# Shared-expert second projection: one 512-column matmul for the high and low weight halves, with the two column halves added on the Vector engine

A Trainium2 kernel in raw Bass, reviewed for correctness before it was run.

## The reference

~~~python
import numpy as np
import jax
import jax.numpy as jnp
def _softmax(x, axis=-1):
    return jax.nn.softmax(x, axis=axis)
def _gelu(x):
    return jax.nn.gelu(x, approximate=True)
def _silu(x):
    return jax.nn.silu(x)
def _sigmoid(x):
    return jax.nn.sigmoid(x)
def _layernorm(x, axis=-1, eps=1e-05):
    m = jnp.mean(x, axis=axis, keepdims=True)
    v = jnp.var(x, axis=axis, keepdims=True)
    return (x - m) / jnp.sqrt(v + eps)
def _scatter_add(tgt, idx, src, axis=0):
    return tgt.at[idx].add(src)
def _segment_sum(src, seg, n):
    return jax.ops.segment_sum(src, seg, n)
kernel_name = 'mk_flamingo_gated_d1_seqx_r4_4e4fe0'
def setup_inputs(seed: int=0):
    np.random.seed(seed)
    _w = jnp.asarray
    def _rec_inputs():
        import jax
        import jax.numpy as jnp
        _rk = jax.random.key(seed)
        x = 7.22e-05 + 1 * jax.random.normal(jax.random.fold_in(_rk, 1), (2, 1024, 256), jnp.float32)
        _lenS = 1024 - jax.random.randint(jax.random.fold_in(_rk, 7), (2,), 0, max(1, 1024 // 4) + 1, jnp.int32)
        _lenS2 = 64 - jax.random.randint(jax.random.fold_in(_rk, 8), (2,), 0, max(1, 64 // 4) + 1, jnp.int32)
        _ctx_768P = jax.random.normal(jax.random.fold_in(_rk, 11), (2, 16, 192), jnp.float32)
        _ctx_768c = jax.random.dirichlet(jax.random.fold_in(_rk, 511), 0.3 * jnp.ones((16,), jnp.float32), (2, 64))
        _ctx_768t = jnp.einsum('bsk,bkd->bsd', _ctx_768c, _ctx_768P)
        _ctx_768t = _ctx_768t * jax.lax.rsqrt(jnp.mean(jnp.square(_ctx_768t)) + 1e-12) * 0.953939
        ctx_768 = -0.000191848 + 0.999787 * (_ctx_768t + 0.3 * jax.random.normal(jax.random.fold_in(_rk, 611), (2, 64, 192), jnp.float32))
        _g = jax.random.normal(jax.random.fold_in(_rk, 9001), (2, 1), jnp.float32)
        _g = jnp.sign(_g) * jnp.maximum(jnp.abs(_g), 1.0) + (_g == 0) * 1.0
        g_xattn = _g[0]
        g_ffn = _g[1]
        return (x, ctx_768, g_xattn, g_ffn)
    x, ctx_768, g_xattn, g_ffn = _rec_inputs()
    def _L0_xattn_setup():
        import jax, jax.numpy as jnp
        import numpy as np
        DIM = 256
        CTX_DIM = 192
        H = 16
        DH = 64
        INNER = H * DH
        EPS = 1e-05
        def layer_norm(x, gamma, beta):
            mu = jnp.mean(x, axis=-1, keepdims=True)
            var = jnp.mean(jnp.square(x - mu), axis=-1, keepdims=True)
            return (x - mu) * jax.lax.rsqrt(var + EPS) * gamma + beta
        key = jax.random.key(seed)
        ks = jax.random.split(key, 8)
        B, N, M = (4, 512, 512)
        x = jax.random.normal(ks[0], (B, N, DIM), dtype=jnp.float32)
        context = jax.random.normal(ks[1], (B, M, CTX_DIM), dtype=jnp.float32)
        g_x = jnp.ones((DIM,), jnp.float32)
        b_x = jnp.zeros((DIM,), jnp.float32)
        g_c = jnp.ones((CTX_DIM,), jnp.float32)
        b_c = jnp.zeros((CTX_DIM,), jnp.float32)
        Wq = jax.random.normal(ks[2], (DIM, INNER), dtype=jnp.float32) / np.sqrt(DIM)
        Wk = jax.random.normal(ks[3], (CTX_DIM, INNER), dtype=jnp.float32) / np.sqrt(CTX_DIM)
        Wv = jax.random.normal(ks[4], (CTX_DIM, INNER), dtype=jnp.float32) / np.sqrt(CTX_DIM)
        Wo = jax.random.normal(ks[5], (INNER, DIM), dtype=jnp.float32) / np.sqrt(INNER)
        return {'x': x, 'context': context, 'g_x': g_x, 'b_x': b_x, 'g_c': g_c, 'b_c': b_c, 'Wq': Wq, 'Wk': Wk, 'Wv': Wv, 'Wo': Wo}
    _L0_xattn_all = _L0_xattn_setup()
    _L0_xattn_in = {k: v for k, v in _L0_xattn_all.items() if k in ('g_x', 'b_x', 'g_c', 'b_c', 'Wq', 'Wk', 'Wv', 'Wo')}
    del _L0_xattn_all
    def _L0_ffn_setup():
        import jax, jax.numpy as jnp
        import numpy as np
        TOP_K = 2
        def gelu(x):
            return jax.nn.gelu(x, approximate=False)
        key = jax.random.key(seed)
        ks = jax.random.split(key, 6)
        B, L, D, H, E, S = (4, 512, 256, 512, 8, 2)
        sd = 0.02
        return {'x': jax.random.normal(ks[0], (B, L, D), dtype=jnp.float32), 'router_w': jax.random.normal(ks[1], (D, E), dtype=jnp.float32) * sd, 'router_b': jnp.zeros((E,), dtype=jnp.float32), 'w1': jax.random.normal(ks[2], (E, D, H), dtype=jnp.float32) * sd, 'b1': jnp.zeros((E, H), dtype=jnp.float32), 'w2': jax.random.normal(ks[3], (E, H, D), dtype=jnp.float32) * sd, 'b2': jnp.zeros((E, D), dtype=jnp.float32), 'sw1': jax.random.normal(ks[4], (S, D, H), dtype=jnp.float32) * sd, 'sb1': jnp.zeros((S, H), dtype=jnp.float32), 'sw2': jax.random.normal(ks[5], (S, H, D), dtype=jnp.float32) * sd, 'sb2': jnp.zeros((S, D), dtype=jnp.float32)}
    _L0_ffn_all = _L0_ffn_setup()
    _L0_ffn_in = {k: v for k, v in _L0_ffn_all.items() if k in ('router_w', 'router_b', 'w1', 'b1', 'w2', 'b2', 'sw1', 'sb1', 'sw2', 'sb2')}
    del _L0_ffn_all
    return {'x': x, 'ctx_768': ctx_768, 'g_xattn': g_xattn, 'g_ffn': g_ffn, 'L0_xattn_g_x': _L0_xattn_in['g_x'], 'L0_xattn_b_x': _L0_xattn_in['b_x'], 'L0_xattn_g_c': _L0_xattn_in['g_c'], 'L0_xattn_b_c': _L0_xattn_in['b_c'], 'L0_xattn_Wq': _L0_xattn_in['Wq'], 'L0_xattn_Wk': _L0_xattn_in['Wk'], 'L0_xattn_Wv': _L0_xattn_in['Wv'], 'L0_xattn_Wo': _L0_xattn_in['Wo'], 'L0_ffn_router_w': _L0_ffn_in['router_w'], 'L0_ffn_router_b': _L0_ffn_in['router_b'], 'L0_ffn_w1': _L0_ffn_in['w1'], 'L0_ffn_b1': _L0_ffn_in['b1'], 'L0_ffn_w2': _L0_ffn_in['w2'], 'L0_ffn_b2': _L0_ffn_in['b2'], 'L0_ffn_sw1': _L0_ffn_in['sw1'], 'L0_ffn_sb1': _L0_ffn_in['sb1'], 'L0_ffn_sw2': _L0_ffn_in['sw2'], 'L0_ffn_sb2': _L0_ffn_in['sb2']}
def reference(x, ctx_768, g_xattn, g_ffn, L0_xattn_g_x, L0_xattn_b_x, L0_xattn_g_c, L0_xattn_b_c, L0_xattn_Wq, L0_xattn_Wk, L0_xattn_Wv, L0_xattn_Wo, L0_ffn_router_w, L0_ffn_router_b, L0_ffn_w1, L0_ffn_b1, L0_ffn_w2, L0_ffn_b2, L0_ffn_sw1, L0_ffn_sb1, L0_ffn_sw2, L0_ffn_sb2):
    import jax
    import jax.numpy as jnp
    def _L0_xattn_ref(x, context, g_x, b_x, g_c, b_c, Wq, Wk, Wv, Wo):
        import jax, jax.numpy as jnp
        import numpy as np
        DIM = 256
        CTX_DIM = 192
        H = 16
        DH = 64
        INNER = H * DH
        EPS = 1e-05
        def layer_norm(x, gamma, beta):
            mu = jnp.mean(x, axis=-1, keepdims=True)
            var = jnp.mean(jnp.square(x - mu), axis=-1, keepdims=True)
            return (x - mu) * jax.lax.rsqrt(var + EPS) * gamma + beta
        B, N, _ = x.shape
        M = context.shape[1]
        xn = layer_norm(x, g_x, b_x)
        cn = layer_norm(context, g_c, b_c)
        q = (xn @ Wq).reshape(B, N, H, DH).transpose(0, 2, 1, 3)
        k = (cn @ Wk).reshape(B, M, H, DH).transpose(0, 2, 1, 3)
        v = (cn @ Wv).reshape(B, M, H, DH).transpose(0, 2, 1, 3)
        scale = jnp.float32(1.0 / np.sqrt(DH))
        sim = jnp.einsum('bhid,bhjd->bhij', q, k) * scale
        attn = jax.nn.softmax(sim, axis=-1)
        out = jnp.einsum('bhij,bhjd->bhid', attn, v)
        out = out.transpose(0, 2, 1, 3).reshape(B, N, INNER)
        return out @ Wo
    def _L0_ffn_ref(x, router_w, router_b, w1, b1, w2, b2, sw1, sb1, sw2, sb2):
        import jax, jax.numpy as jnp
        import numpy as np
        TOP_K = 2
        def gelu(x):
            return jax.nn.gelu(x, approximate=False)
        B, L, D = x.shape
        E = router_b.shape[0]
        S = sw1.shape[0]
        xf = x.reshape(-1, D)
        sh = gelu(jnp.einsum('nd,sdh->snh', xf, sw1) + sb1[:, None, :])
        shared_out = (jnp.einsum('snh,shd->nd', sh, sw2) + sb2.sum(0)) / S
        gates = xf @ router_w + router_b
        topv, topi = jax.lax.top_k(gates, TOP_K)
        probs = jax.nn.softmax(topv, axis=-1)
        comb = jnp.einsum('nke,nk->ne', jax.nn.one_hot(topi, E, dtype=xf.dtype), probs)
        h = gelu(jnp.einsum('nd,edh->enh', xf, w1) + b1[:, None, :])
        y = jnp.einsum('enh,ehd->end', h, w2) + b2[:, None, :]
        moe_out = jnp.einsum('ne,end->nd', comb, y)
        return (shared_out + moe_out).reshape(B, L, D)
    x = x + jnp.tanh(g_xattn[0]) * _L0_xattn_ref(_layernorm(x, axis=-1), ctx_768, L0_xattn_g_x, L0_xattn_b_x, L0_xattn_g_c, L0_xattn_b_c, L0_xattn_Wq, L0_xattn_Wk, L0_xattn_Wv, L0_xattn_Wo)
    x = x + jnp.tanh(g_ffn[0]) * _L0_ffn_ref(_layernorm(x, axis=-1), L0_ffn_router_w, L0_ffn_router_b, L0_ffn_w1, L0_ffn_b1, L0_ffn_w2, L0_ffn_b2, L0_ffn_sw1, L0_ffn_sb1, L0_ffn_sw2, L0_ffn_sb2)
    return x
_drawn_inputs = setup_inputs
def setup_inputs(seed=0):
    import zlib
    import numpy as np
    out = dict(_drawn_inputs(seed))
    spreads = {'L0_xattn_g_x': (1.0, 0.2),
     'L0_xattn_b_x': (0.0, 0.496),
     'L0_xattn_g_c': (1.0, 0.2),
     'L0_xattn_b_c': (0.0, 0.1),
     'L0_ffn_router_b': (0.0, 0.1),
     'L0_ffn_b1': (0.0, 0.529),
     'L0_ffn_b2': (0.0, 0.1),
     'L0_ffn_sb1': (0.0, 0.498),
     'L0_ffn_sb2': (0.0, 0.1)}
    factors = {}
    for name, (base, spread) in spreads.items():
        noise = np.random.default_rng([zlib.crc32(name.encode()), seed]).standard_normal(out[name].shape)
        drawn = base * np.exp(spread * noise) if base else spread * noise
        out[name] = jnp.asarray(drawn.astype(out[name].dtype))
    for name, factor in factors.items():
        out[name] = (out[name] * factor).astype(out[name].dtype)
    return out
~~~

## The kernel before

This version passed the check below.

Parts that the change does not touch are left out, as marked.

~~~python
import numpy as np
import concourse.bass as bass
from concourse import mybir
from contextlib import ExitStack
F32 = mybir.dt.float32
F32R = mybir.dt.float32r
I32 = mybir.dt.int32
U32 = mybir.dt.uint32
ALU = mybir.AluOpType
ACT = mybir.ActivationFunctionType
AX = mybir.AxisListType
P = 128
BATCH, SEQ, D = 2, 1024, 256
TOK = BATCH * SEQ
NT = TOK // P
TPB = SEQ // P
KD = D // P
H, DH, CTX, CDIM = 16, 64, 64, 192
NPAIR = H // 2
HJ = H * CTX
KC, CK = 2, CDIM // 2
E, S, HID = 8, 2, 512
HC = HID // P
SHC = S * HC
TOPK = 2
SLOT_TILES = TOK * TOPK // P + E - 1
SLOTS = SLOT_TILES * P
DOUBLES = (TOK * TOPK // P - E) // 2
SINGLES = SLOT_TILES - 2 * DOUBLES
DOUBLE0 = 6
SINGLE1 = DOUBLE0 + 2 * DOUBLES
SUB = 256
TPS = SUB // P
NSUB = TOK // SUB
EARLY = 6
PAIRS = SHC // 2
BANK = 512
INNER = H * DH
EPS = 1e-5
SCALE = 1.0 / np.sqrt(DH)
BIAS_ROWS = E + S
GROUPS = ((0, 4), (4, 8), (8, NT))
RANK_TILES = NT // 2
RANKED = (slice(0, RANK_TILES), slice(RANK_TILES, NT))
LEAD = 4
GROUP_OUT = 4
NAME_TILES = (E - 1) * NT + SLOT_TILES
NAME = 3
IN_FLIGHT = 4
BACK = 4
COPIES = 3
GAP = 32
BLOCKS = P // GAP
def build(nc, x, ctx, g_xattn, g_ffn, g_x, b_x, g_c, b_c, Wq, Wk, Wv, Wo,
          router_w, router_b, w1, b1, w2, b2, sw1, sb1, sw2, sb2, out):
    st = ExitStack()
    with st:
        def sb(name, shape, dt=F32):
            return st.enter_context(nc.sbuf_tensor(name, shape, dt))
        def sem(name):
            return st.enter_context(nc.semaphore(name))
        psum = st.enter_context(nc.psum_tensor("psum", [P, 8 * BANK], F32))
        bank = [psum[:, i * BANK:(i + 1) * BANK] for i in range(8)]
        y_rows = nc.dram_tensor("y_rows", [TOK, D], F32, kind="Internal").ap()
        sw_lo_kept = nc.dram_tensor("sw_lo_kept", [P, 2 * S * KD * HID], F32, kind="Internal").ap()
        names = nc.dram_tensor("names", [NAME_TILES * P, NAME], F32, kind="Internal").ap()
        y_tok = nc.dram_tensor("y_tok", [TOPK * TOK + NAME_TILES * P, D], F32, kind="Internal").ap()
        HT_WORDS, W_WORDS, SW_WORDS = SHC * SUB, E * HC * D, S * KD * HID
        AT_X = 0
        AT_COLS = AT_X + NT * D
        AT_Y = AT_COLS + 2 * KD * SUB
        AT_YT = AT_Y + 2 * KC * INNER
        AT_W = AT_YT + KD * TOK
        AT_SW = AT_W + 2 * W_WORDS
        AT_STEP = AT_SW + 4 * SW_WORDS
        AT_W2 = AT_STEP + 2 * SUB * 2 + 2 * HT_WORDS
        END = AT_W2 + W_WORDS
        AT_W2_HI = AT_YT + EARLY * KD * SUB - W_WORDS
        assert AT_W2_HI >= AT_COLS
        ALIGN = 32
        origin = -(-nc.sbuf_base // ALIGN) * ALIGN
        sb("mapped", [P, END])
        def at_words(name, shape, word, dt=F32):
            return nc.alloc_sbuf_tensor_at(name, shape, dt, offset=origin + 4 * word)
        def split(name, shape, hi_word, lo_word):
            return (at_words(name + "_hi", shape, hi_word, F32R), at_words(name + "_lo", shape, lo_word, F32R))
        xs_all = at_words("xs_all", [P, NT, D], AT_X)
        no_names = at_words("no_names", [P, NAME_TILES, NAME], AT_COLS)
        assert NAME_TILES * NAME <= 2 * KD * SUB
        yT = at_words("yT", [P, NT, KD, P], AT_YT)
        A_WORDS = BATCH * KD * HJ
        A = split("A", [P, BATCH, KD, HJ], AT_W, AT_W + A_WORDS)
        VW = split("VW", [P, BATCH, NPAIR, D], AT_W + 2 * A_WORDS, AT_W + 3 * A_WORDS)
        w1_raw = at_words("w1_raw", [P, E, KD, HID], AT_W)
        w1_s = split("w1", [P, E, KD, HID], AT_W + W_WORDS, AT_W)
        w2_raw = at_words("w2_raw", [P, E, HC, D], AT_W2)
        w2_s = split("w2", [P, E, HC, D], AT_W2_HI, AT_W2)
        sw_raw = at_words("sw_raw", [P, 2 * SW_WORDS], AT_SW + 2 * SW_WORDS)
        sw_s = split("sw", [P, 2 * SW_WORDS], AT_SW, AT_SW + 2 * SW_WORDS)
        w1_cur = at_words("w1_cur", [P, 2, 2, KD, HID], AT_SW + 2 * SW_WORDS, F32R)
        sw1_s = [v[:, 0:SW_WORDS].rearrange("p (s k n) -> p s k n", s=S, k=KD) for v in sw_s]
        sw2_s = [v[:, SW_WORDS:].rearrange("p (m n) -> p m n", m=SHC) for v in sw_s]
        wk_sb = at_words("wk_sb", [P, KC, INNER], AT_Y)
        wv_sb = at_words("wv_sb", [P, KC, INNER], AT_Y + KC * INNER)
        wq_sb = at_words("wq_sb", [P, KD, INNER], AT_YT)
        wo_sb = at_words("wo_sb", [P, NPAIR, D], AT_YT + KD * INNER)
        b2_split = at_words("b2_split", [COPIES * GAP, D], AT_Y, F32R)
        def row_of(word, specs):
            got = []
            for name, shape, dt in specs:
                got.append(at_words(name, shape, word, dt))
                word += int(np.prod(shape[1:]))
                word = -(-word // 8) * 8
            return got, word
        (ctx_sb, cn, cnT, kbd, wqT), end = row_of(AT_W + 2 * A_WORDS, [
            ("ctx_sb", [P, CDIM], F32), ("cn", [P, CDIM], F32), ("cnT", [P, KC, P], F32),
# ... lines 117 to 124 left out
        NVEC, NCVEC = SHC + 2 * KD + E * HC, 2 * KC
        PADT, PADE = RANK_TILES // 2, E // 2
        (vec_rows, cvec_rows, b2_rows, st1, ones, before, iota_e_i, iota_tile_i, iota_slot_i,
         iota_e, iota_tile, iota_slot, oh, chosen, run_a0, run_a1, run_b0, run_b1, run_e0, run_e1, full_tile, tiles_e,  tot, place, picked, pos_f, passed,
         emap_f, first_row, unused, two_u, ends_s, moved, moved_f, val, idx, prob, dif, ex, den, mv1, ve1, ra, rq, rb, r1, mx, sm, rinv, lg, v8, i8), end = row_of(scratch, [
# ... lines 130 to 147 left out
             ("rinv", [P, 2, H], F32), ("lg", [P, 2, E], F32), ("v8", [P, 2, 8], F32), ("i8", [P, 2, 8], U32)])
        assert AT_W2 <= scratch and end <= END, (scratch, end, END)
        run_t, run_e = ((run_a0, run_a1), (run_b0, run_b1)), (run_e0, run_e1)
        ohp = picked
# ... lines 152 to 156 left out
        SUB_WORDS = 2 * KD * SUB + 4 * SUB + 2 * HT_WORDS
# ... lines 158 to 166 left out
        AT_HS, AT_HR = AT_STEP, AT_STEP + HID
        AT_XST = AT_HR + HC * P + 2 * D
        AT_HR_HI = AT_XST + 2 * KD * P + 2 * D
# ... lines 170 to 175 left out
        PAIR_WORDS = 2 * SUB
# ... lines 177 to 207 left out
        NK = 2
        ld_k = [sem(f"ld_k{i}") for i in range(NK)]
        NX, NQ = 4, 2
# ... lines 211 to 247 left out
        pair_summed, summed = sem("pair_summed"), sem("summed")
        table_loaded = [sem(f"table_loaded{i}") for i in range(IN_FLIGHT)]
        got = [sem(f"got{i}") for i in range(NT // GROUP_OUT)]
        xsl_loaded = [sem(f"xsl_loaded{i}") for i in range(2)]
        xsl2_loaded = [sem(f"xsl2_loaded{i}") for i in range(2)]
        half_used, sw_moved = (sem(n) for n in ("half_used", "sw_moved"))
        w1_moved = sem("w1_moved")
        xt_psum, xt_hi, xt_lo, b1_ready, h_psum, h_ready, ht_psum, ht_raw, ht_hi, ht_lo, ye_psum, ye_ready = (
            sem(n) for n in ("xt_psum", "xt_hi", "xt_lo", "b1_ready", "h_psum", "h_ready", "ht_psum", "ht_raw", "ht_hi",
                             "ht_lo", "ye_psum", "ye_ready"))
        y_stored = [sem(f"y_stored{i}") for i in range(2)]
        bias_psum = sem("bias_psum")
        out_ready, out_stored = sem("out_ready"), sem("out_stored")
        x_rows = x.rearrange("b (t p) d -> p (b t) d", p=P)
        out_rows = out.rearrange("b (t p) d -> p (b t) d", p=P)
        y_row_tiles = y_rows.rearrange("(t p) d -> t p d", p=P)
        name_tiles = names.rearrange("(s p) c -> s p c", p=P)
        y_tiles = [y_tok[i * TOK:(i + 1) * TOK, :].rearrange("(t p) d -> p t d", p=P) for i in range(TOPK)]
        block = st.enter_context(nc.Block())
        def at(t):
            return bass.ds(t, 1)
        def peeled(t):
            return isinstance(t, int)
        STEPS = range(-LEAD, NT + 3)
        LOOP0, LOOP1 = LEAD, NT - LEAD
        ROWS_FIRST = (NT - 2, NT - 1, NT)
        TOGETHER = 4
        WQ_BANK, K_BANKS, VEC_BANK = 1, (5, 6), 7
        WQ_DVE, WQ_ACT = (0, 1), (2, 3)
        CVEC_BANK, CN_BANKS = 2, (0, 3)
        WARM, WARM_CVEC, WARM_MORE = 8, 4, 5
        FOLD_BANK, FOLDS = 1, 8
        FOLD_HALVES = (range(0, FOLDS // 2), range(FOLDS // 2, FOLDS))
        V_BANKS = (6, 7)
        VW_BANKS = (4, 5, 0, 1, 6, 7, 2, 3)
        VW_AHEAD, VW_FIRST = 2, 4
        VW_ORDER = ((0, 0), (0, 2), (1, 0), (1, 2), (0, 4), (0, 6), (1, 4), (1, 6))
        def attention(eng, step, before={}):
# ... lines 286 to 289 left out
            with eng.Fori(0, (LOOP1 - LOOP0) // TOGETHER) as j:
                for u in range(TOGETHER):
                    step(LOOP0 + u + j * TOGETHER, u % 2, lambda t: True, None, u == 0)
            for i in range(LOOP1, STEPS.stop):
                if i in before:
                    before[i]()
                step(i, i % 2, lambda t: 0 <= t < NT, i)
        SW_PIECES = LOOP1 - LOOP0
        SW_PIECE = 2 * SW_WORDS // SW_PIECES
        SPLIT = 2
# ... lines 300 to 304 left out
        LATER = (0, 1)
        NAMED_FIRST, NAMED_PACE, NAMED_FROM = 4, 2, 4
        DELAY = 3
        HALVES = (range(0, PAIRS // 2), range(PAIRS // 2, PAIRS))
        FIRST_PARTS = (range(0, 1), range(1, 4), range(4, 5), range(5, 7), range(7, 2 * PAIRS))
# ... lines 310 to 318 left out
        HS_TURNS = DOUBLE0
# ... lines 320 to 337 left out
        LAST = NSUB - 1
        assert LAST == EARLY + 1
        ACC, LAST_ACC = 6, 2
        GROUPS_OUT = (3, 0, 1, 2)
# ... lines 342 to 347 left out
        def _(sp):
# ... lines 349 to 356 left out
            n = NT // NX
            sp.dma_start(xs_all[:, 0:n, :], x_rows[:, 0:n, :]).then_inc(ld_x[0], 16)
            sp.dma_start(wv_sb[0:CK], Wv.rearrange("(k p) n -> p k n", p=CK)).then_inc(ld_v, 16)
            for i in range(1, NX):
                sp.dma_start(xs_all[:, i * n:(i + 1) * n, :], x_rows[:, i * n:(i + 1) * n, :]).then_inc(ld_x[i], 16)
            sp.dma_start(wo_sb[:, :, :], Wo.rearrange("(c p) n -> p c n", p=P)).then_inc(ld_o, 16)
            sp.dma_start(sw_raw[:, 0:SW_WORDS].rearrange("p (s k n) -> p s k n", s=S, k=KD),
# ... lines 364 to 426 left out
            def store_late(c):
                for t in range(c * TPS, (c + 1) * TPS):
                    sp.wait_ge(out_ready, t - EARLY * TPS + 1)
                    sp.dma_start(out_rows[:, t, :], xs_all[:, t, :]).then_inc(out_stored, 16)
            for n, g in enumerate(GROUPS_OUT[1:]):
                sp.wait_ge(summed, n + 2)
                sp.dma_start(out_rows[:, group(g), :], xs_all[:, group(g), :]).then_inc(out_stored, 16)
                if n == 0:
                    store_late(EARLY)
            store_late(LAST)
            sp.wait_ge(out_stored, 16 * (len(GROUPS_OUT) - 1 + NT - EARLY * TPS))
        @block.gpsimd
        def _(pool):
# ... lines 440 to 467 left out
            def twice_first(n_group):
# ... lines 469 to 474 left out
                pool.wait_ge(r1_step, n + 2)
                nc.gpsimd.tensor_tensor(rq[:, g], ra[:, g], ra[:, g], ALU.mult).then_inc(r1_step, 1)
            def twice_last(n_group):
                first, end = GROUPS[n_group]
                g, n = slice(first, end), n_group * 6
                pool.wait_ge(r1_step, n + 3)
                nc.gpsimd.tensor_tensor(rq[:, g], rq[:, g], mv1[:, g, 1], ALU.mult).then_inc(r1_step, 1)
                pool.wait_ge(r1_step, n + 4)
                nc.gpsimd.tensor_scalar(rq[:, g], rq[:, g], EPS, None, ALU.add).then_inc(r1_step, 1)
                pool.wait_ge(r1_step, n + 5)
                nc.gpsimd.tensor_tensor(rb[:, g], rq[:, g], minus_half[:, g], ALU.pow).then_inc(r1_step, 1)
                pool.wait_ge(r1_step, n + 6)
                nc.gpsimd.tensor_tensor(r1[:, g], ra[:, g], rb[:, g], ALU.mult).then_inc(r1_ready, 1)
            def twice(n_group):
                twice_first(n_group)
# ... lines 490 to 623 left out
        def _(act):
# ... lines 625 to 751 left out
            def activations_kept(c, j, buffers):
                _, stage, (hT_h, _) = buffers
                act.wait_ge(sh_raw, c * PAIRS + (j + 1))
                nc.scalar.activation(hT_h[:, 2 * j:2 * j + 2, :], stage[:, j % 2, :, :], ACT.Copy).then_inc(sh_hi, 1)
            def shared(c, buffers, pairs=range(PAIRS), copies=(), ahead=None):
                for j in pairs:
# ... lines 758 to 885 left out
        def _(pe):
# ... lines 887 to 921 left out
            pe.wait_ge(ld_small, 64)
            nc.tensor.transpose(bank[VEC_BANK][:, 0:NVEC], vec_rows[:, :], ident[0:NVEC, 0:NVEC]).then_inc(vec_psum, 1)
            def fold(half):
                for n in FOLD_HALVES[half]:
# ... lines 926 to 962 left out
            def step(i, par, has, fixed, turn=False):
# ... lines 964 to 1048 left out
                if has(i):
                    pe.wait_ge(pt_hi_ready, i + 1)
                    if fixed is None or i >= 1:
                        pe.wait_ge(x1_ready, i)
                    output(((pt_hi, VW[0]), (pt_hi, VW[1])), True, False)
                    pe.wait_ge(pt_lo_ready, i + 1)
                    if fixed == 1 or not has(i + 2):
                        output(((pt_lo, VW[0]),), False, True).then_inc(o_psum, 1)
                if fixed == NT:
                    hidden_first(4)
                    project_first(0, range(1))
                if has(i - 1):
                    pe.wait_ge(y_ready, i)
                    for k in range(KD):
                        last = nc.tensor.transpose(bank[7][:, k * P:(k + 1) * P], ybuf[:, q, k * P:(k + 1) * P], ident[:, :])
                    last.then_inc(yt_psum, 1)
                if has(i) and has(i + 2) and fixed != 1:
                    output(((pt_lo, VW[0]),), False, True).then_inc(o_psum, 1)
                if fixed == NT:
                    project_first(1, range(1))
                    project_first_rest(0, range(1))
            def hidden(c, buffers, pairs=range(PAIRS), parts=None):
                (cols_h, cols_l), _, _ = buffers
                pe.wait_ge(cols_ready, c + 1)
                for j, us in parts or [(j, range(2)) for j in pairs]:
                    if (not peeled(c) or c >= 1) and 0 in us:
                        pe.wait_ge(sh_raw, (c - 1) * PAIRS + (j + 1))
                    for u in us:
                        s, hc = (2 * j + u) // HC, (2 * j + u) % HC
                        n = 0
                        for w_part, x_part in ((sw1_s[0], cols_h), (sw1_s[1], cols_h), (sw1_s[0], cols_l)):
                            for k in range(KD):
                                last = nc.tensor.matmul(bank[2 + j][:, u * SUB:(u + 1) * SUB],
                                                        w_part[:, s, k, hc * P:(hc + 1) * P], x_part[:, :, k, :],
                                                        start=(n == 0), stop=(n == 3 * KD - 1))
                                n += 1
                    if 1 in us:
                        last.then_inc(sh_psum, 1)
            def later_biases(c):
                pe.wait_ge(cur_ready, turn_of(c) + 1)
                for t in range(TPS):
                    last = nc.tensor.matmul(bank[1][:, t * D:(t + 1) * D], bias_w[:, 1, t * P:(t + 1) * P],
                                            bias_rows[:, :], start=True, stop=True)
                last.then_inc(bias_psum, 1)
            def projection(buffers, acc):
                _, _, (hT_h, hT_l) = buffers
                def products(j, h_part, w_parts, start=False, stop=False, tiles=range(TPS)):
                    for t in tiles:
                        for m in (2 * j, 2 * j + 1):
                            for w_part in w_parts:
                                last = nc.tensor.matmul(bank[acc + t][:, 0:D], h_part[:, m, t * P:(t + 1) * P],
                                                        w_part[:, m, :],
                                                        start=start and m == 2 * j and w_part is w_parts[0],
                                                        stop=stop and m == 2 * j + 1)
                        if stop:
                            last.then_inc(acc_psum, 1)
                    return last
                def add_bias(turn, slot):
                    pe.wait_ge(cur_ready, turn_of(turn) + 1)
                    for t in range(TPS):
                        nc.tensor.matmul(bank[acc + t][:, 0:D], bias_w[:, slot, t * P:(t + 1) * P], bias_rows[:, :],
                                         start=False, stop=False)
                return products, hT_h, hT_l, add_bias
            def project(c, buffers, with_bias=True, with_later=False, acc=ACC, bias=None, ahead=None):
                products, hT_h, hT_l, add_bias = projection(buffers, acc)
                turn, slot = bias or (c, 0)
                if acc == ACC:
                    pe.wait_ge(acc_free, c * TPS + TPS)
                for j in range(PAIRS):
                    if j == PAIRS - 1 and ahead:
                        ahead()
                    pe.wait_ge(sh_hi, c * PAIRS + (j + 1))
                    products(j, hT_h, sw2_s, start=(j == 0))
                    if j == 1 and with_bias:
                        add_bias(turn, slot)
                        if with_later:
                            later_biases(c)
                    if j >= 1:
                        pe.wait_ge(sh_lo, c * PAIRS + j)
                        products(j - 1, hT_l, sw2_s[0:1])
                pe.wait_ge(sh_lo, c * PAIRS + PAIRS)
                products(PAIRS - 1, hT_l, sw2_s[0:1], stop=True)
            def fold_all():
                fold(0)
                fold(1)
            COUNTS = RANK_TILES * E
            def count_choices(n, ahead, totals):
                pe.wait_ge(chosen_ready, n + 1)
                group = chosen[:, RANKED[n], :].rearrange("p t e -> p (t e)")
                nc.tensor.matmul(ahead, before[:, :], group, start=True, stop=True)
                nc.tensor.matmul(totals, ones[:, :], group, start=True, stop=True).then_inc(count_psum, 1)
            def first_counts():
                pe.wait_ge(sub_ready, NT - 1)
                count_choices(0, bank[3][:, 0:COUNTS], bank[3][:, COUNTS:2 * COUNTS])
            def hidden_first(n):
                if n == 0:
                    pe.wait_ge(sw_ready, SW_PIECES)
                if n == 1:
                    pe.wait_ge(rank_read, 1)
                hidden(0, early, parts=[(w // 2, range(w % 2, w % 2 + 1)) for w in FIRST_PARTS[n]])
            def project_first(j, tiles):
                pe.wait_ge(sh_hi, j + 1)
                products(j, hT_h, sw2_s, start=(j == 0), tiles=tiles)
            def project_first_rest(j, tiles):
                pe.wait_ge(sh_lo, j + 1)
                products(j, hT_l, sw2_s[0:1], tiles=tiles)
            products, hT_h, hT_l, _ = projection(early, ACC)
            attention(pe, step, {-3: fold_all, -2: value_heads, -1: values})
            for j in range(2):
                project_first(j, range(1, TPS))
            for j in range(2, PAIRS):
                project_first(j, range(TPS))
                project_first_rest(j - 2, range(1, TPS) if j == 2 else range(TPS))
            for j in range(2, PAIRS):
                pe.wait_ge(sh_lo, j + 1)
                products(j, hT_l, sw2_s[0:1], stop=(j == PAIRS - 1))
            count_choices(1, bank[0][:, 0:COUNTS], bank[1][:, 0:COUNTS])
            hidden(1, early)
            project(1, early, with_bias=False)
            def shared_step(c, buffers, with_later=False):
                hidden(c, buffers, range(1, 2) if with_later else HALVES[0])
                hidden(c, buffers, HALVES[1])
                project(c, buffers, with_later=with_later, ahead=lambda: hidden(c + 1, buffers, range(1)))
            pe.wait_ge(rows_moved, BLOCKS * COPIES * 16)
            shared_step(SPLIT, early)
            with pe.Fori(DELAY, DELAY + len(LATER)) as c:
                shared_step(c, early, with_later=True)
            def turn(s, par):
                pe.wait_ge(xsl_loaded[par], 16 * (s // 2 + 1) if s < DOUBLE0 else 16 * (s // 2 + 1) - 16 * (DOUBLES // 2))
                if s >= 2:
                    pe.wait_ge(xt_lo, s - 1)
                for k in range(KD):
                    last = nc.tensor.transpose(bank[par][:, k * P:(k + 1) * P], xsl[:, par, k * P:(k + 1) * P], ident[:, :])
                last.then_inc(xt_psum, 1)
            def give(s, par, u):
# ... lines 1184 to 1186 left out
                n, e = 0, expert(u)
                for h_part, w_part in ((hr_hi, w2_s[0]), (hr_hi, w2_s[1]), (hr_lo, w2_s[0])):
                    for m in range(HC):
                        last = nc.tensor.matmul(bank[6 + par][:, 0:D], h_part[:, par, m, :],
                                                w_part[:, at(e), m, :].rearrange("p e n -> p (e n)"),
                                                start=(n == 0), stop=(n == 3 * HC - 1))
                        n += 1
                last.then_inc(ye_psum, 1)
            def turn_wide(rows, loaded, times, s, par):
                for n in range(2):
# ... lines 1197 to 1199 left out
                    for k in range(KD):
                        last = nc.tensor.transpose(bank[par][:, k * 2 * P + n * P:k * 2 * P + (n + 1) * P],
                                                   rows[:, n, k * P:(k + 1) * P], ident[:, :])
                    last.then_inc(xt_psum, 1)
            def give_wide(s, n):
                e = expert(n)
                pe.wait_ge(ye_ready, s)
                for h in range(2):
                    pe.wait_ge(ht_lo, s + (h + 1))
                    for t in range(2):
                        for i, (h_part, w_part) in enumerate(((hr2_hi, w2_s[0]), (hr2_hi, w2_s[1]), (hr2_lo, w2_s[0]))):
                            for m in (2 * h, 2 * h + 1):
                                last = nc.tensor.matmul(bank[6 + t][:, 0:D], h_part[:, m, t * P:(t + 1) * P],
                                                        w_part[:, at(e), m, :].rearrange("p e n -> p (e n)"),
                                                        start=(h == 0 and i == 0 and m == 0),
                                                        stop=(h == 1 and i == 2 and m == HC - 1))
                        if h == 1:
                            last.then_inc(ye_psum, 1)
                    if h == 0:
                        last.then_inc(half_used, 2)
            last_early = EARLY - 1
            products, hT_h, hT_l, add_bias = projection(early, ACC)
            def last_hi(j):
                pe.wait_ge(sh_hi, last_early * PAIRS + (j + 1))
                return products(j, hT_h, sw2_s, start=(j == 0))
            def last_lo(j):
                pe.wait_ge(sh_lo, last_early * PAIRS + (j + 1))
                products(j, hT_l, sw2_s[0:1], stop=(j == PAIRS - 1))
            def last_early_sub():
                hidden(last_early, early, range(1, 2))
                pe.wait_ge(acc_free, last_early * TPS + TPS)
                last_hi(0).then_inc(first_pair_used, 1)
                hidden(last_early, early, HALVES[1])
                last_hi(1)
                add_bias(last_early, 0)
                last_lo(0)
                turn(0, 0)
                last_lo(1)
                last_hi(2)
            def left_of_last_early(s):
# ... lines 1240 to 1244 left out
            def step(s, par):
# ... lines 1246 to 1253 left out
                n, e = 0, expert(s)
                for x_part, w_part in ((xsT_hi, w1_s[0]), (xsT_hi, w1_s[1]), (xsT_lo, w1_s[0])):
                    for k in range(KD):
                        last = nc.tensor.matmul(bank[2 + par][:, :], x_part[:, k, :],
                                                w_part[:, at(e), k, :].rearrange("p e n -> p (e n)"),
                                                start=(n == 0), stop=(n == 3 * KD - 1))
                        n += 1
# ... lines 1261 to 1267 left out
                if s == SINGLE1 + 1:
                    give_wide(s - 3, 1)
                elif s >= 2 and s != SINGLE1:
                    if s == 2:
                        pe.wait_ge(w2_ready, E)
# ... lines 1273 to 1333 left out
        def _(dve):
# ... lines 1335 to 1343 left out
            TABLES = 11
            def rank_tables():
# ... lines 1346 to 1349 left out
                nc.vector.tensor_scalar(cnT[0:CK, 1, :], bank[CN_BANKS[1]][0:CK, 0:P], gc_col[:, 1:2], bc_col[:, 1:2],
                                        ALU.mult, ALU.add).then_inc(cnt_ready, 1)
                dve.wait_ge(counters, 6)
                dve.wait_ge(consts, 1)
# ... lines 1354 to 1358 left out
                dve.wait_ge(tables_ready, TABLES - 1)
                nc.vector.tensor_scalar(first_row[:, :], iota_e[:, :], float(TOK), None, ALU.mult).then_inc(tables_ready, 1)
            rank_tables()
            def statistics(first, end):
                for t in range(first, end):
                    if t % (NT // NX) == 0:
                        dve.wait_ge(ld_x[t // (NT // NX)], 16)
                    nc.vector.bn_stats(st1[:, t, :], xs_all[:, t, :]).then_inc(st1_ready, 1)
            def moments(first, end):
                for t in range(first, end):
# ... lines 1369 to 1395 left out
            def small_things():
# ... lines 1397 to 1400 left out
                nc.vector.tensor_tensor(b2_split[r, :], b2_rows[r, :], b2_split[r, :].bitcast(F32), ALU.subtract
                                        ).then_inc(b2_ready, 1)
                nc.vector.tensor_scalar(half_tg[:, :], tg[:, 1:2], 1.0 / S, None, ALU.mult).then_inc(htg_ready, 1)
            def alone():
                dve.wait_ge(consts, 2)
            def step(i, par, has, fixed, turn=False):
# ... lines 1407 to 1422 left out
                if has(i - 1):
# ... lines 1424 to 1428 left out
                    dve.wait_ge(x1_ready, i)
                    nc.vector.bn_stats(st2[:, q, :], row).then_inc(st2_ready, 1)
                if has(i + 4):
                    if fixed == 0:
# ... lines 1433 to 1438 left out
                    nc.vector.tensor_scalar(zbuf[:, par, :], xs_all[:, at(t), :].rearrange("p a d -> p (a d)"),
                                            mv1[:, at(t), 0:1].rearrange("p a d -> p (a d)"), r1[:, at(t)],
                                            ALU.subtract, ALU.mult).then_inc(z_ready, 1)
                if fixed == -2:
                    statistics(*GROUPS[2])
# ... lines 1444 to 1556 left out
            def position(n, k):
                g = RANKED[n]
                link(nc.vector.tensor_tensor(picked[:, k, g, :], oh[:, k, g, :], place[:, g, :], ALU.mult))
                link(nc.vector.tensor_reduce(pos_f[:, k, g], picked[:, k, g, :], AX.X, ALU.add))
                nc.vector.tensor_copy(pos[:, k, g], pos_f[:, k, g]).then_inc(pos_ready, 1)
            COUNTS = RANK_TILES * E
# ... lines 1563 to 1569 left out
            def bias_weights(c, *later):
                tiles = [comb[:, bass.ds(b * TPS, TPS), :] for b in (c, *later)]
                for n, part in enumerate(tiles):
                    halves = comb_s[:, n, :, 0:COPIES * BIAS_ROWS].rearrange("p t (n e) -> p t n e", n=COPIES)
                    last = nc.vector.tensor_copy(halves[:, :, 0::2, :], part.unsqueeze(2).broadcast_to([P, TPS, 2, BIAS_ROWS]))
                last.then_inc(comb_step, 1)
                dve.wait_ge(comb_step, 3 * turn_of(c) + 1)
                for n, part in enumerate(tiles):
                    last = nc.vector.tensor_tensor(comb_s[:, n, :, BIAS_ROWS:2 * BIAS_ROWS], part,
                                                   comb_s[:, n, :, 0:BIAS_ROWS].bitcast(F32), ALU.subtract)
# ... lines 1580 to 1583 left out
                last.then_inc(comb_step, 1)
                dve.wait_ge(comb_step, 3 * turn_of(c) + 3)
                for n in range(1 + len(later)):
                    last = nc.vector.tensor_tensor(
                        bias_w[:, n, :].rearrange("p (t b j) -> p t b j", t=TPS, b=BLOCKS),
                        comb_t[:, n, :].rearrange("p (t j) -> p t j", t=TPS).unsqueeze(2).broadcast_to([P, TPS, BLOCKS, GAP]),
                        block_of[:, :].unsqueeze(1).unsqueeze(3).broadcast_to([P, TPS, BLOCKS, GAP]), ALU.mult)
                last.then_inc(cur_ready, 1)
            def add_shared(c, t, done):
                dve.wait_ge(acc_psum, c * TPS + (t + 1))
                row = xs_all[:, at(c * TPS + t), :].rearrange("p a d -> p (a d)")
                nc.vector.scalar_tensor_tensor(row, bank[6 + t][:, 0:D], half_tg[:, 0:1], row, ALU.mult, ALU.add
                                               ).then_inc(done, 1)
            def add_later(c):
                dve.wait_ge(bias_psum, c - DELAY + 1)
                for t in range(TPS):
                    row = xs_all[:, at((c - DELAY) * TPS + t), :].rearrange("p a d -> p (a d)")
                    nc.vector.scalar_tensor_tensor(row, bank[1][:, t * D:(t + 1) * D], half_tg[:, 0:1], row, ALU.mult,
                                                   ALU.add)
            hidden_rest(0, 2, early)
            hidden_rest(0, 3, early)
            columns_rest(1, early)
            choose(1)
            weigh(1)
            dve.wait_ge(htg_ready, 1)
# ... lines 1609 to 1620 left out
            for k in range(TOPK):
                link(nc.vector.tensor_tensor(ohp[:, k, :, :], oh[:, k, :, :],
                                             prob[:, k, :].unsqueeze(2).broadcast_to([P, NT, E]), ALU.mult))
            link(nc.vector.tensor_tensor(place[:, :, :], ohp[:, 0, :, :], ohp[:, 1, :, :], ALU.add))
            link(nc.vector.memset(comb[:, :, :], 1.0))
            link(nc.vector.tensor_scalar(comb[:, :, 0:E], place[:, :, :], float(S), None, ALU.mult))
            hidden_rest(1, 2, early)
            hidden_rest(1, 3, early)
# ... lines 1629 to 1637 left out
            in_pairs = run_e[1 - f][:, 1, :]
            link(nc.vector.tensor_scalar(in_pairs[:, PADE:], pairs, float(DOUBLES), 2.0, ALU.min, ALU.mult))
            link(nc.vector.tensor_tensor(ends_s[:, :], ends, in_pairs[:, PADE:], ALU.subtract))
            link(nc.vector.tensor_tensor(two_u[:, :], in_pairs[:, PADE:], in_pairs[:, PADE - 1:PADE + E - 1], ALU.subtract))
            link(nc.vector.tensor_scalar(unused[:, 1, :], two_u[:, :], -1.0, float(NT), ALU.mult, ALU.add))
            link(nc.vector.tensor_scalar(unused[:, 0, :], tiles_e[:, :], -1.0, float(NT), ALU.mult, ALU.add))
            link(nc.vector.tensor_tensor(unused[:, 0, 0:E - 1], unused[:, 0, 0:E - 1], two_u[:, 1:E], ALU.add))
            parts = ((slice(0, SINGLES), ends_s[:, 0:E - 1]), (slice(SINGLES, SLOT_TILES), in_pairs[:, PADE:PADE + E - 1]))
# ... lines 1646 to 1742 left out
            def double(d, par, s, j):
# ... lines 1744 to 1750 left out
                bias_of(2 + par, par).then_inc(b1_ready, 2)
                more = d is None or d + 2 < DOUBLES
                if more:
                    fetch(2 + par, s + (4 + SINGLES - DOUBLE0))
# ... lines 1755 to 1778 left out
            hidden_left(SLOT_TILES - 1, (SLOT_TILES - 1) % 2)
            def add_got(n):
                g = GROUPS_OUT[n]
                dve.wait_ge(got[g], 16 * TOPK)
                nc.vector.tensor_tensor(y_got[0][:, group(g), :], y_got[0][:, group(g), :], y_got[1][:, group(g), :],
                                        ALU.add).then_inc(pair_summed, 1)
                dve.wait_ge(pair_summed, n + 1)
                nc.vector.tensor_tensor(xs_all[:, group(g), :], xs_all[:, group(g), :], y_got[0][:, group(g), :],
                                        ALU.add).then_inc(summed, 1)
            def add_last(c, acc):
                for t in range(TPS):
                    dve.wait_ge(acc_psum, c * TPS + (t + 1))
                    nc.vector.scalar_tensor_tensor(xs_all[:, c * TPS + t, :], bank[acc + t][:, 0:D], half_tg[:, 0:1],
                                                   xs_all[:, c * TPS + t, :], ALU.mult, ALU.add).then_inc(out_ready, 1)
            columns_rest(LAST, final)
            hidden_rests(EARLY, late)
            hidden_rests(LAST, final, rests=[lambda: add_got(0)])
            dve.wait_ge(summed, 1)
            add_got(1)
            add_last(EARLY, ACC)
            add_got(2)
            add_got(3)
            add_last(LAST, LAST_ACC)
_INS = ['x', 'ctx_768', 'g_xattn', 'g_ffn', 'L0_xattn_g_x', 'L0_xattn_b_x', 'L0_xattn_g_c', 'L0_xattn_b_c', 'L0_xattn_Wq',
        'L0_xattn_Wk', 'L0_xattn_Wv', 'L0_xattn_Wo', 'L0_ffn_router_w', 'L0_ffn_router_b', 'L0_ffn_w1', 'L0_ffn_b1',
        'L0_ffn_w2', 'L0_ffn_b2', 'L0_ffn_sw1', 'L0_ffn_sb1', 'L0_ffn_sw2', 'L0_ffn_sb2']
def kernel(**inputs):
# ... lines 1806 to 1811 left out
    for name in _INS:
        a = _np.ascontiguousarray(inputs[name])
        arrays[f"in_{name}"] = a
        args.append(nc.dram_tensor(f"in_{name}", a.shape, _mybir.dt.from_np(a.dtype), kind="ExternalInput").ap())
    out = nc.dram_tensor("out_0", (BATCH, SEQ, D), F32, kind="ExternalOutput").ap()
    build(nc, *args, out)
    r = _run(nc, [arrays], core_ids=[0])
    return r.results[0]["out_0"]
~~~

## The change

The shared experts' down projection multiplied each high activation block by the high weights and then by the low weights, in two matmuls of 256 columns into the same accumulator. The change views the high and low weight tensors, which lie next to each other in SBUF, as one tensor, and streams both past a single stationary load. High products land in columns 0:256 of the bank and low-weight products in columns 256:512. The Vector engine then adds the two halves to the residual row in two steps ordered by a new semaphore, `half_added`, so the matmul count for the high activations is halved.

~~~diff
--- before.py
+++ after.py
@@ -97,8 +97,10 @@
         w2_s = split("w2", [P, E, HC, D], AT_W2_HI, AT_W2)
         sw_raw = at_words("sw_raw", [P, 2 * SW_WORDS], AT_SW + 2 * SW_WORDS)
         sw_s = split("sw", [P, 2 * SW_WORDS], AT_SW, AT_SW + 2 * SW_WORDS)
         w1_cur = at_words("w1_cur", [P, 2, 2, KD, HID], AT_SW + 2 * SW_WORDS, F32R)
+        sw_both = at_words("sw_both", [P, 2, 2 * SW_WORDS], AT_SW, F32R)
+        sw2_both = sw_both[:, :, SW_WORDS:].rearrange("p h (m n) -> p h m n", m=SHC)
         sw1_s = [v[:, 0:SW_WORDS].rearrange("p (s k n) -> p s k n", s=S, k=KD) for v in sw_s]
         sw2_s = [v[:, SW_WORDS:].rearrange("p (m n) -> p m n", m=SHC) for v in sw_s]
         wk_sb = at_words("wk_sb", [P, KC, INNER], AT_Y)
         wv_sb = at_words("wv_sb", [P, KC, INNER], AT_Y + KC * INNER)
@@ -256,9 +258,9 @@
             sem(n) for n in ("xt_psum", "xt_hi", "xt_lo", "b1_ready", "h_psum", "h_ready", "ht_psum", "ht_raw", "ht_hi",
                              "ht_lo", "ye_psum", "ye_ready"))
         y_stored = [sem(f"y_stored{i}") for i in range(2)]
         bias_psum = sem("bias_psum")
-        out_ready, out_stored = sem("out_ready"), sem("out_stored")
+        half_added, out_ready, out_stored = sem("half_added"), sem("out_ready"), sem("out_stored")
         x_rows = x.rearrange("b (t p) d -> p (b t) d", p=P)
         out_rows = out.rearrange("b (t p) d -> p (b t) d", p=P)
         y_row_tiles = y_rows.rearrange("(t p) d -> t p d", p=P)
         name_tiles = names.rearrange("(s p) c -> s p c", p=P)
@@ -1094,13 +1096,11 @@
                 _, _, (hT_h, hT_l) = buffers
                 def products(j, h_part, w_parts, start=False, stop=False, tiles=range(TPS)):
                     for t in tiles:
                         for m in (2 * j, 2 * j + 1):
-                            for w_part in w_parts:
-                                last = nc.tensor.matmul(bank[acc + t][:, 0:D], h_part[:, m, t * P:(t + 1) * P],
-                                                        w_part[:, m, :],
-                                                        start=start and m == 2 * j and w_part is w_parts[0],
-                                                        stop=stop and m == 2 * j + 1)
+                            last = nc.tensor.matmul(bank[acc + t][:, 0:w_parts * D], h_part[:, m, t * P:(t + 1) * P],
+                                                    sw2_both[:, 0:w_parts, m, :], start=start and m == 2 * j,
+                                                    stop=stop and m == 2 * j + 1)
                         if stop:
                             last.then_inc(acc_psum, 1)
                     return last
                 def add_bias(turn, slot):
@@ -1117,18 +1117,18 @@
                 for j in range(PAIRS):
                     if j == PAIRS - 1 and ahead:
                         ahead()
                     pe.wait_ge(sh_hi, c * PAIRS + (j + 1))
-                    products(j, hT_h, sw2_s, start=(j == 0))
+                    products(j, hT_h, 2, start=(j == 0))
                     if j == 1 and with_bias:
                         add_bias(turn, slot)
                         if with_later:
                             later_biases(c)
                     if j >= 1:
                         pe.wait_ge(sh_lo, c * PAIRS + j)
-                        products(j - 1, hT_l, sw2_s[0:1])
+                        products(j - 1, hT_l, 1)
                 pe.wait_ge(sh_lo, c * PAIRS + PAIRS)
-                products(PAIRS - 1, hT_l, sw2_s[0:1], stop=True)
+                products(PAIRS - 1, hT_l, 1, stop=True)
             def fold_all():
                 fold(0)
                 fold(1)
             COUNTS = RANK_TILES * E
@@ -1147,12 +1147,12 @@
                     pe.wait_ge(rank_read, 1)
                 hidden(0, early, parts=[(w // 2, range(w % 2, w % 2 + 1)) for w in FIRST_PARTS[n]])
             def project_first(j, tiles):
                 pe.wait_ge(sh_hi, j + 1)
-                products(j, hT_h, sw2_s, start=(j == 0), tiles=tiles)
+                products(j, hT_h, 2, start=(j == 0), tiles=tiles)
             def project_first_rest(j, tiles):
                 pe.wait_ge(sh_lo, j + 1)
-                products(j, hT_l, sw2_s[0:1], tiles=tiles)
+                products(j, hT_l, 1, tiles=tiles)
             products, hT_h, hT_l, _ = projection(early, ACC)
             attention(pe, step, {-3: fold_all, -2: value_heads, -1: values})
             for j in range(2):
                 project_first(j, range(1, TPS))
@@ -1160,9 +1160,9 @@
                 project_first(j, range(TPS))
                 project_first_rest(j - 2, range(1, TPS) if j == 2 else range(TPS))
             for j in range(2, PAIRS):
                 pe.wait_ge(sh_lo, j + 1)
-                products(j, hT_l, sw2_s[0:1], stop=(j == PAIRS - 1))
+                products(j, hT_l, 1, stop=(j == PAIRS - 1))
             count_choices(1, bank[0][:, 0:COUNTS], bank[1][:, 0:COUNTS])
             hidden(1, early)
             project(1, early, with_bias=False)
             def shared_step(c, buffers, with_later=False):
@@ -1220,12 +1220,12 @@
             last_early = EARLY - 1
             products, hT_h, hT_l, add_bias = projection(early, ACC)
             def last_hi(j):
                 pe.wait_ge(sh_hi, last_early * PAIRS + (j + 1))
-                return products(j, hT_h, sw2_s, start=(j == 0))
+                return products(j, hT_h, 2, start=(j == 0))
             def last_lo(j):
                 pe.wait_ge(sh_lo, last_early * PAIRS + (j + 1))
-                products(j, hT_l, sw2_s[0:1], stop=(j == PAIRS - 1))
+                products(j, hT_l, 1, stop=(j == PAIRS - 1))
             def last_early_sub():
                 hidden(last_early, early, range(1, 2))
                 pe.wait_ge(acc_free, last_early * TPS + TPS)
                 last_hi(0).then_inc(first_pair_used, 1)
@@ -1592,8 +1592,11 @@
             def add_shared(c, t, done):
                 dve.wait_ge(acc_psum, c * TPS + (t + 1))
                 row = xs_all[:, at(c * TPS + t), :].rearrange("p a d -> p (a d)")
                 nc.vector.scalar_tensor_tensor(row, bank[6 + t][:, 0:D], half_tg[:, 0:1], row, ALU.mult, ALU.add
+                                               ).then_inc(half_added, 1)
+                dve.wait_ge(half_added, c * TPS + (t + 1))
+                nc.vector.scalar_tensor_tensor(row, bank[6 + t][:, D:2 * D], half_tg[:, 0:1], row, ALU.mult, ALU.add
                                                ).then_inc(done, 1)
             def add_later(c):
                 dve.wait_ge(bias_psum, c - DELAY + 1)
                 for t in range(TPS):
@@ -1787,10 +1790,14 @@
                                         ALU.add).then_inc(summed, 1)
             def add_last(c, acc):
                 for t in range(TPS):
                     dve.wait_ge(acc_psum, c * TPS + (t + 1))
-                    nc.vector.scalar_tensor_tensor(xs_all[:, c * TPS + t, :], bank[acc + t][:, 0:D], half_tg[:, 0:1],
-                                                   xs_all[:, c * TPS + t, :], ALU.mult, ALU.add).then_inc(out_ready, 1)
+                    row = xs_all[:, c * TPS + t, :]
+                    nc.vector.scalar_tensor_tensor(row, bank[acc + t][:, 0:D], half_tg[:, 0:1], row, ALU.mult, ALU.add
+                                                   ).then_inc(half_added, 1)
+                    dve.wait_ge(half_added, c * TPS + (t + 1))
+                    nc.vector.scalar_tensor_tensor(row, bank[acc + t][:, D:2 * D], half_tg[:, 0:1], row, ALU.mult, ALU.add
+                                                   ).then_inc(out_ready, 1)
             columns_rest(LAST, final)
             hidden_rests(EARLY, late)
             hidden_rests(LAST, final, rests=[lambda: add_got(0)])
             dve.wait_ge(summed, 1)
~~~

## The check

The check is the build for the chip, then a run in the instruction-level simulator with its race detector on. The run must end, and the outputs must be finite and agree with the reference within bounds. The ways it can end:

A. it passes
B. a data race: two accesses to the same memory (SBUF, PSUM or DRAM) that nothing orders, a PSUM bank conflict among them
C. a semaphore race: a wait that different increments can meet, or an increment or clear that is not ordered with a wait and can change what the wait sees
D. deadlock or hang: instructions wait on each other for ever, whether the build finds the cycle, the simulator stops, or the run times out
E. NaN or inf turns up in an output or on the way
F. wrong values: finite, but they differ from the reference by more than the check allows
G. a read of memory that was never written or still holds another tile's data, or an access out of bounds
H. the build refuses the kernel: no space, an operand or instruction that the hardware rules do not allow, or a check of the builder such as low-precision accumulation
I. the chip stops the program with an error

## The review, before the run

**Weight view.** `sw_s` puts hi at `AT_SW` and lo at `AT_SW + 2 * SW_WORDS`. `sw_both` is `[P, 2, 2 * SW_WORDS]` at `AT_SW`, so index 0 is hi and index 1 is lo. `SW_WORDS` = 2·2·512 = 2048 and `SHC * D` = 8·256 = 2048, so `sw2_both` splits exactly. The step between halves is 4096 elements, which fits a 16-bit step. The view ends at `AT_STEP`, inside the map.

**Operand shapes.** The moving operand is `[P, 2, 256]` against an output of `[P, 512]`. `hidden` already streams a 3-D `x_part[:, :, k, :]` into a 2-D output. The expert step already streams 512 F32R columns into a whole bank. The output is exactly one 2 KiB bank.

**Accumulation bits.** The first write is `products(0, hT_h, 2, start=True)`, where m = 0 covers columns 0:512 with start. All later matmuls have start false and add:
- the high-activation products for j = 1..3 cover both halves;
- `hT_l` products and `add_bias` touch 0:256 only, where the bits are already set.

The peeled first sub keeps this order per tile: tile 0 starts inside attention, tile 1 after it. The upper half never sees a matmul with stop set. The Trainium skill's PSUM page says that flag has no effect on the chip, and a synchronised read of it is legal. A stricter group check in the tools is a small risk.

**Upper halves of the accumulator banks.** Columns 256:512 of banks 6 and 7, and of 2 and 3 for the last sub, are newly written. In the visible code, expert outputs use `bank[6 + par][:, 0:D]`, attention's transposes use columns 0:256 of bank 7, and later biases use bank 1. The old starting matmul already claimed the whole bank, and its conflicts are judged per bank. A reader of the upper half on another engine that nothing orders with that matmul would already have clashed.

For `LAST_ACC` = 2, the hidden pairs fill banks 2 and 3 to column 512, and Scalar must have read them first. The ordering for t = 1 into bank 3 lies in code not shown. It was needed before the change too.

**PSUM reuse.** The next `project` waits on `acc_free`. In `add_shared` the `done` increment has moved to the second read, which itself waits for the first. PE cannot overwrite either half early. Nothing is written to a tile's bank after its `acc_psum` increment, because the low-activation products come last and matmuls complete in order.

**`half_added` counts.** There is one increment per tile, and the wait is `c * TPS + (t + 1)`. Calls for c = 0..5 in `add_shared` and 6, 7 in `add_last` give 16 in total. The formula matches `acc_psum`. It needs tiles in ascending order with none skipped. Only the Vector engine increments and waits, so no foreign increment can meet the wait.

**Row read-after-write.** The second `scalar_tensor_tensor` reads the row that the first wrote, and `dve.wait_ge(half_added, ...)` orders them. The store waits on `out_ready`, now raised only by the second add. Its count is still four.

**Weight lifetime.** `w1_cur` overlays sw lo. Each call reads the same low-weight rows as before, at the same point in PE order. `last_hi(0).then_inc(first_pair_used, 1)` still marks the last matmul of that pair. The new operand strides over sw1 lo without reading it. Only a detector that used bounding intervals would object.

**Numerics.** hi·hi, lo·hi and hi·lo are all still summed and scaled by the same `half_tg`. Only the association of the sum changes. Each add takes one PSUM tensor and one SBUF tensor.

**Remaining callers.** Every visible `products` call passes 1 or 2. A hidden caller still passing `sw2_s` would fail at build, and `left_of_last_early` most likely goes through `last_hi` and `last_lo`.

**Least trusted place:** the upper half of bank 7 at the end of attention, and bank 3 in the last sub, because their other users are partly not shown.

Chances: A 0.75, B 0.08, C 0.01, D 0.03, E 0.01, F 0.05, G 0.02, H 0.04, I 0.01.

Forecast: A.

## The result

The version read memory that it had not written, or went out of bounds.

~~~text
RuntimeError: Attempt to read data for sbuf tensor sw_both_66 (id: 24) accessed memory that's potentially conflicting with
  - sw_hi_63 (line 84, 
~~~

## The repair

A later version passed the same check. Against the failing version:

~~~diff
--- before.py
+++ after.py
@@ -90,21 +90,21 @@
         yT = at_words("yT", [P, NT, KD, P], AT_YT)
         A_WORDS = BATCH * KD * HJ
         A = split("A", [P, BATCH, KD, HJ], AT_W, AT_W + A_WORDS)
         VW = split("VW", [P, BATCH, NPAIR, D], AT_W + 2 * A_WORDS, AT_W + 3 * A_WORDS)
         w1_raw = at_words("w1_raw", [P, E, KD, HID], AT_W)
         w1_s = split("w1", [P, E, KD, HID], AT_W + W_WORDS, AT_W)
         w2_raw = at_words("w2_raw", [P, E, HC, D], AT_W2)
         w2_s = split("w2", [P, E, HC, D], AT_W2_HI, AT_W2)
         sw_raw = at_words("sw_raw", [P, 2 * SW_WORDS], AT_SW + 2 * SW_WORDS)
-        sw_s = split("sw", [P, 2 * SW_WORDS], AT_SW, AT_SW + 2 * SW_WORDS)
+        sw_both = at_words("sw_both", [P, 2, 2 * SW_WORDS], AT_SW, F32R)
+        sw_s = [sw_both[:, i, :] for i in range(2)]
         w1_cur = at_words("w1_cur", [P, 2, 2, KD, HID], AT_SW + 2 * SW_WORDS, F32R)
-        sw_both = at_words("sw_both", [P, 2, 2 * SW_WORDS], AT_SW, F32R)
         sw2_both = sw_both[:, :, SW_WORDS:].rearrange("p h (m n) -> p h m n", m=SHC)
         sw1_s = [v[:, 0:SW_WORDS].rearrange("p (s k n) -> p s k n", s=S, k=KD) for v in sw_s]
         sw2_s = [v[:, SW_WORDS:].rearrange("p (m n) -> p m n", m=SHC) for v in sw_s]
         wk_sb = at_words("wk_sb", [P, KC, INNER], AT_Y)
         wv_sb = at_words("wv_sb", [P, KC, INNER], AT_Y + KC * INNER)
         wq_sb = at_words("wq_sb", [P, KD, INNER], AT_YT)
         wo_sb = at_words("wo_sb", [P, NPAIR, D], AT_YT + KD * INNER)
         b2_split = at_words("b2_split", [COPIES * GAP, D], AT_Y, F32R)
         def row_of(word, specs):
~~~

## Why

**The fault.** The change gives the shared-expert weights another name:

`sw_both = at_words("sw_both", [P, 2, 2 * SW_WORDS], AT_SW, F32R)`

`at_words` calls `nc.alloc_sbuf_tensor_at`, so this is a new SBUF tensor laid over memory that other tensors already cover. `split("sw", ...)` had made `sw_hi` at `AT_SW` and `sw_lo` at `AT_SW + 2 * SW_WORDS`. With `SW_WORDS` = 2048, `sw_both` covers words 0 to 8191 from `AT_SW`: first all of `sw_hi` (4096 words), then all of `sw_lo`.

`sw_both` is new in this change, so the diff holds every use of it. It feeds `sw2_both`, and `sw2_both` is used once, as the moving operand in `products`: `sw2_both[:, 0:w_parts, m, :]`. Nothing writes through either name. The lines that fill the weights are not printed, but the change does not touch them, so the split weights still arrive through the older tensors, `sw_hi` for the high half.

So the high half, at least, belongs to `sw_hi` when a matmul reads it as `sw_both`. The simulator refuses that: "Attempt to read data for sbuf tensor sw_both_66 (id: 24) accessed memory that's potentially conflicting with", and the first tensor it names is `sw_hi_63`.

The first printed caller is `project_first(0, range(1))` under `fixed == NT`. It passes `w_parts` = 2 and so reads both halves. The printed part of the message does not name the instruction.

The kernel's other overlays do not prove that such a read is allowed. `b2_split` shares `AT_Y` with `wk_sb`, but it is written as `b2_split[r, :]` and read as `b2_split[r, :].bitcast(F32)`, through one tensor.

**The repair.** Two lines carry it. `sw_both` is now allocated in place of `split("sw", ...)`, and `sw_s = [sw_both[:, i, :] for i in range(2)]` makes the halves views of it. The code that fills the halves through `sw_s` now writes `sw_both`, so writer and reader share one tensor. `sw_hi` and `sw_lo` no longer exist as separate tensors.

The `sw_both` line had to move above the `sw_s` line, which now needs it. `sw2_both` and `sw1_s` are unchanged context. `w1_cur` and `sw_raw` remain separate overlays of the low half.

Addresses, shape and dtype stay the same, and no semaphore or instruction is edited. The repair therefore corrects the ownership that the tool tracks, and changes no data. It does not switch the check off, because `sw_both` is still a tracked tensor.

The printed repair leaves the 512-column matmul, the `half_added` waits and the upper bank halves as they were. Since that version passed, they were not at fault.

**Not settled.** The tool text breaks off after "line 84, ", so whether `sw_lo` was listed too is not shown. Slicing the weight operand differently while keeping three separate tensors was not run.

## On a chip

Probably only the checker objects. The code reads the same addresses that `sw_hi` and `sw_lo` occupy, and the Trainium skill's page "SBUF — State Buffer" describes an operand as a start address with steps and counts, with nothing in it for a tensor's name. No run on a chip is shown.

## The review in hindsight

The review gave G 0.02 and missed the fault. The step that went wrong is under "Weight view": it proved that `sw_both` covers the right words and then stopped, as if the right address made the read legal.

The same gap recurs under "Weight lifetime". It settled which bytes the operand reads and which it strides over, without asking through which tensor the bytes had been written.

The printed code and the diff were enough to suspect it. `at_words` allocates a tensor; it does not make a view. `sw_both` is new, and its only derived name, `sw2_both`, appears only as a matmul input. A search for a write through either name finds none, while `sw_s` is still built by `split`. The review asked whether the bytes were the right ones, but not through which tensor they were written.

Its other findings (`half_added` counts, accumulation bits, `acc_free` order, operand shapes) stand, since the repaired version passed with those lines unchanged. Its least-trusted place, the upper halves of the PSUM banks, was not where the kernel failed.

## What to carry to other kernels

When a change adds a second name for memory already in use, check whether the name is a view of the tensor that is written or a fresh allocation at the same address. For a fresh allocation, look for a write through that name before its first read; if there is none, the simulator can refuse the read even though every address is right. To read two adjacent buffers as one operand, allocate the whole once and slice the parts from it, so that writer and reader share one tensor.
